# Fewer semaphore increments in the first edge pass, with the gathers paced across a trip

A Trainium2 kernel in raw Bass, reviewed for correctness before it was run.

## The reference

~~~python
import numpy as np
import jax
import jax.numpy as jnp
def _softmax(x, axis=-1):
    return jax.nn.softmax(x, axis=axis)
def _gelu(x):
    return jax.nn.gelu(x, approximate=True)
def _silu(x):
    return jax.nn.silu(x)
def _sigmoid(x):
    return jax.nn.sigmoid(x)
def _layernorm(x, axis=-1, eps=1e-05):
    m = jnp.mean(x, axis=axis, keepdims=True)
    v = jnp.var(x, axis=axis, keepdims=True)
    return (x - m) / jnp.sqrt(v + eps)
def _scatter_add(tgt, idx, src, axis=0):
    return tgt.at[idx].add(src)
def _segment_sum(src, seg, n):
    return jax.ops.segment_sum(src, seg, n)
kernel_name = 'mk_gnn_preln_d4_gnn_r32_810ac8'
def setup_inputs(seed: int=0):
    np.random.seed(seed)
    _w = jnp.asarray
    def _rec_inputs():
        import jax
        import jax.numpy as jnp
        _gk = jax.random.key(seed)
        x = -0.0005121 + 1.001 * jax.random.normal(jax.random.fold_in(_gk, 1), (3125, 64), jnp.float32)
        _s = jax.random.randint(jax.random.fold_in(_gk, 2), (50000,), 0, 3125, jnp.int32)
        _d = jax.random.randint(jax.random.fold_in(_gk, 3), (50000,), 0, 3125, jnp.int32)
        _loop = jnp.arange(3125, dtype=jnp.int32)
        src = jnp.concatenate([_s, _d, _loop])
        dst = jnp.concatenate([_d, _s, _loop])
        _o = jnp.argsort(dst, stable=True)
        src = src[_o]
        dst = dst[_o]
        edge_attr_64 = 0.000241658 + 0.999772 * jax.random.normal(jax.random.fold_in(_gk, 12), (103125, 64), jnp.float32)
        edge_attr_8 = 0.000113954 + 0.49997 * jax.random.normal(jax.random.fold_in(_gk, 13), (103125, 8), jnp.float32)
        edge_weight = jax.random.uniform(jax.random.fold_in(_gk, 15), (103125,), jnp.float32, 0.0, 1.39999)
        return (x, src, dst, edge_attr_64, edge_attr_8, edge_weight)
    x, src, dst, edge_attr_64, edge_attr_8, edge_weight = _rec_inputs()
    def _L0_gnn_setup():
        import jax, jax.numpy as jnp
        import numpy as np
        NEG_SLOPE = 0.2
        LN_EPS = 1e-05
        key = jax.random.key(seed)
        k1, k2, k3, k4 = jax.random.split(key, 4)
        N, E, Din, Dout = (50000, 31250, 64, 64)
        h = jax.random.normal(k1, (N, Din), dtype=jnp.float32)
        edge_index = jax.random.randint(k2, (2, E), 0, N, dtype=jnp.int32)
        W = jax.random.normal(k3, (Dout, Din), dtype=jnp.float32) / np.sqrt(Din)
        a = jax.random.normal(k4, (1, 2 * Dout), dtype=jnp.float32) * 0.1
        ln_gamma = jnp.ones((Dout,), dtype=jnp.float32)
        ln_beta = jnp.zeros((Dout,), dtype=jnp.float32)
        return {'h': h, 'edge_index': edge_index, 'W': W, 'a': a, 'ln_gamma': ln_gamma, 'ln_beta': ln_beta}
    _L0_gnn_all = _L0_gnn_setup()
    _L0_gnn_in = {k: v for k, v in _L0_gnn_all.items() if k in ('W', 'a', 'ln_gamma', 'ln_beta')}
    del _L0_gnn_all
    def _L1_gnn_setup():
        import jax, jax.numpy as jnp
        import numpy as np
        N, K, D, S, B, H = (256, 16, 64, 8, 64, 4)
        E = N * K
        F = D * (1 + S)
        HID = 64
        def _mlp(x, W1, W2, W3):
            h = jax.nn.gelu(x @ W1)
            h = jax.nn.gelu(h @ W2)
            return h @ W3
        key = jax.random.key(seed)
        ks = jax.random.split(key, 12)
        def w(k, shape):
            return jax.random.normal(k, shape, jnp.float32) / np.sqrt(shape[0])
        node_feat = jax.random.normal(ks[0], (N, D), jnp.float32)
        edge_sh = jax.random.normal(ks[1], (E, S), jnp.float32) * 0.5
        edge_inv = jax.random.normal(ks[2], (E, B), jnp.float32)
        edge_weight_cutoff = jax.random.uniform(ks[3], (E,), jnp.float32, 0.05, 1.4)
        edge_src = jax.random.randint(ks[4], (E,), 0, N, jnp.int32)
        edge_dst = jnp.repeat(jnp.arange(N, dtype=jnp.int32), K)
        return {'node_feat': node_feat, 'edge_sh': edge_sh, 'edge_inv': edge_inv, 'edge_weight_cutoff': edge_weight_cutoff, 'Wk1': w(ks[5], (B, HID)), 'Wk2': w(ks[6], (HID, HID)), 'Wk3': w(ks[7], (HID, F)), 'Wv1': w(ks[8], (B, HID)), 'Wv2': w(ks[9], (HID, HID)), 'Wv3': w(ks[10], (HID, F)), 'W_logit': jax.random.normal(ks[11], (2 * D, H), jnp.float32) / np.sqrt(2 * D), 'W_out': jax.random.normal(jax.random.fold_in(key, 99), (F, D), jnp.float32) / np.sqrt(F), 'edge_src': edge_src, 'edge_dst': edge_dst}
    _L1_gnn_all = _L1_gnn_setup()
    _L1_gnn_in = {k: v for k, v in _L1_gnn_all.items() if k in ('Wk1', 'Wk2', 'Wk3', 'Wv1', 'Wv2', 'Wv3', 'W_logit', 'W_out')}
    del _L1_gnn_all
    def _L2_gnn_setup():
        import jax, jax.numpy as jnp
        import numpy as np
        N_NODES = 50000
        N_EDGES = 25000
        F_IN = 64
        CHANNELS = 64
        ATTN_SLOPE = 0.2
        OUT_SLOPE = 0.3
        key = jax.random.key(seed)
        ks = jax.random.split(key, 7)
        x = jax.random.normal(ks[0], (N_NODES, F_IN), dtype=jnp.float32)
        edge_src = jax.random.randint(ks[1], (N_EDGES,), 0, N_NODES, dtype=jnp.int64)
        edge_dst = jax.random.randint(ks[2], (N_EDGES,), 0, N_NODES, dtype=jnp.int64)
        W = jax.random.normal(ks[3], (F_IN, CHANNELS), dtype=jnp.float32) / np.sqrt(F_IN)
        a_src = jax.random.normal(ks[4], (CHANNELS,), dtype=jnp.float32) / np.sqrt(CHANNELS)
        a_dst = jax.random.normal(ks[5], (CHANNELS,), dtype=jnp.float32) / np.sqrt(CHANNELS)
        b = jnp.zeros((CHANNELS,), dtype=jnp.float32)
        return {'x': x, 'W': W, 'a_src': a_src, 'a_dst': a_dst, 'b': b, 'edge_src': edge_src, 'edge_dst': edge_dst}
    _L2_gnn_all = _L2_gnn_setup()
    _L2_gnn_in = {k: v for k, v in _L2_gnn_all.items() if k in ('W', 'a_src', 'a_dst', 'b')}
    del _L2_gnn_all
    def _L3_gnn_setup():
        import jax, jax.numpy as jnp
        import numpy as np
        N_NODES = 3125
        N_EDGES = 100000
        DIM = 64
        key = jax.random.key(seed)
        k1, k2, k3, k4 = jax.random.split(key, 4)
        features = jax.random.normal(k1, (N_NODES, DIM), dtype=jnp.float32)
        attn_w = jax.random.normal(k2, (2 * DIM,), dtype=jnp.float32) / np.sqrt(2 * DIM)
        src = jax.random.randint(k3, (N_EDGES,), 0, N_NODES, dtype=jnp.int32)
        dst = jax.random.randint(k4, (N_EDGES,), 0, N_NODES, dtype=jnp.int32)
        return {'features': features, 'attn_w': attn_w, 'src': src, 'dst': dst}
    _L3_gnn_all = _L3_gnn_setup()
    _L3_gnn_in = {k: v for k, v in _L3_gnn_all.items() if k in ('attn_w',)}
    del _L3_gnn_all
    return {'x': x, 'src': src, 'dst': dst, 'edge_attr_64': edge_attr_64, 'edge_attr_8': edge_attr_8, 'edge_weight': edge_weight, 'L0_gnn_W': _L0_gnn_in['W'], 'L0_gnn_a': _L0_gnn_in['a'], 'L0_gnn_ln_gamma': _L0_gnn_in['ln_gamma'], 'L0_gnn_ln_beta': _L0_gnn_in['ln_beta'], 'L1_gnn_Wk1': _L1_gnn_in['Wk1'], 'L1_gnn_Wk2': _L1_gnn_in['Wk2'], 'L1_gnn_Wk3': _L1_gnn_in['Wk3'], 'L1_gnn_Wv1': _L1_gnn_in['Wv1'], 'L1_gnn_Wv2': _L1_gnn_in['Wv2'], 'L1_gnn_Wv3': _L1_gnn_in['Wv3'], 'L1_gnn_W_logit': _L1_gnn_in['W_logit'], 'L1_gnn_W_out': _L1_gnn_in['W_out'], 'L2_gnn_W': _L2_gnn_in['W'], 'L2_gnn_a_src': _L2_gnn_in['a_src'], 'L2_gnn_a_dst': _L2_gnn_in['a_dst'], 'L2_gnn_b': _L2_gnn_in['b'], 'L3_gnn_attn_w': _L3_gnn_in['attn_w']}
def reference(x, src, dst, edge_attr_64, edge_attr_8, edge_weight, L0_gnn_W, L0_gnn_a, L0_gnn_ln_gamma, L0_gnn_ln_beta, L1_gnn_Wk1, L1_gnn_Wk2, L1_gnn_Wk3, L1_gnn_Wv1, L1_gnn_Wv2, L1_gnn_Wv3, L1_gnn_W_logit, L1_gnn_W_out, L2_gnn_W, L2_gnn_a_src, L2_gnn_a_dst, L2_gnn_b, L3_gnn_attn_w):
    import jax
    import jax.numpy as jnp
    def _L0_gnn_ref(h, edge_index, W, a, ln_gamma, ln_beta):
        import jax, jax.numpy as jnp
        import numpy as np
        NEG_SLOPE = 0.2
        LN_EPS = 1e-05
        N, Dout = (h.shape[0], W.shape[0])
        src, dst = (edge_index[0], edge_index[1])
        hW = h @ W.T
        a1, a2 = (a[0, :Dout], a[0, Dout:])
        s1 = hW @ a1
        s2 = hW @ a2
        e = jax.nn.leaky_relu(s1[src] + s2[dst], NEG_SLOPE)
        m = jax.ops.segment_max(e, src, num_segments=N)
        ex = jnp.exp(e - m[src])
        denom = jax.ops.segment_sum(ex, src, num_segments=N)
        att = ex / denom[src]
        msg = att[:, None] * hW[src]
        h_prime = jnp.zeros_like(hW).at[dst].add(msg)
        x = hW + h_prime
        mu = jnp.mean(x, axis=-1, keepdims=True)
        var = jnp.var(x, axis=-1, keepdims=True)
        return (x - mu) * jax.lax.rsqrt(var + LN_EPS) * ln_gamma + ln_beta
    def _L1_gnn_ref(node_feat, edge_sh, edge_inv, edge_weight_cutoff, Wk1, Wk2, Wk3, Wv1, Wv2, Wv3, W_logit, W_out, edge_src, edge_dst):
        import jax, jax.numpy as jnp
        import numpy as np
        N, K, D, S, B, H = (256, 16, 64, 8, 64, 4)
        E = N * K
        F = D * (1 + S)
        HID = 64
        def _mlp(x, W1, W2, W3):
            h = jax.nn.gelu(x @ W1)
            h = jax.nn.gelu(h @ W2)
            return h @ W3
        n_nodes = node_feat.shape[0]
        n_edges, d = (edge_src.shape[0], node_feat.shape[1])
        s = edge_sh.shape[1]
        x_src = node_feat[edge_src]
        def f(W1, W2, W3):
            tp = (x_src[:, :, None] * edge_sh[:, None, :]).reshape(n_edges, d * s)
            out1 = jnp.concatenate([x_src, tp], axis=-1)
            out2 = _mlp(edge_inv, W1, W2, W3)
            return out1 * out2
        edge_key = f(Wk1, Wk2, Wk3)
        q = node_feat[edge_dst]
        k0 = edge_key[:, :d]
        k1 = edge_key[:, d:].reshape(n_edges, d, s)
        scal = jnp.concatenate([q * k0, jnp.einsum('ed,eds,es->ed', q, k1, edge_sh)], axis=-1)
        edge_logit = scal @ W_logit
        node_logit_max = jax.ops.segment_max(edge_logit, edge_dst, num_segments=n_nodes)
        exp = edge_weight_cutoff[:, None] * jnp.exp(edge_logit - node_logit_max[edge_dst])
        z = jax.ops.segment_sum(exp, edge_dst, num_segments=n_nodes)
        z = jnp.where(z == 0.0, 1.0, z)
        alpha = exp / z[edge_dst]
        edge_v = f(Wv1, Wv2, Wv3)
        edge_v = edge_v.reshape(n_edges, H, F // H) * jnp.sqrt(jax.nn.relu(alpha))[:, :, None]
        edge_v = edge_v.reshape(n_edges, F)
        node_out = jax.ops.segment_sum(edge_v, edge_dst, num_segments=n_nodes)
        return node_out @ W_out
    def _L2_gnn_ref(x, W, a_src, a_dst, b, edge_src, edge_dst):
        import jax, jax.numpy as jnp
        import numpy as np
        N_NODES = 50000
        N_EDGES = 25000
        F_IN = 64
        CHANNELS = 64
        ATTN_SLOPE = 0.2
        OUT_SLOPE = 0.3
        N = x.shape[0]
        h = x @ W
        s_src = h @ a_src
        s_dst = h @ a_dst
        e = jax.nn.leaky_relu(s_src[edge_src] + s_dst[edge_dst], ATTN_SLOPE)
        m = jax.ops.segment_max(e, edge_dst, num_segments=N)
        ex = jnp.exp(e - m[edge_dst])
        denom = jax.ops.segment_sum(ex, edge_dst, num_segments=N)
        alpha = ex / jnp.maximum(denom[edge_dst], 1e-09)
        out = jax.ops.segment_sum(alpha[:, None] * h[edge_src], edge_dst, num_segments=N) + b
        return jax.nn.leaky_relu(out, OUT_SLOPE)
    def _L3_gnn_ref(features, attn_w, src, dst):
        import jax, jax.numpy as jnp
        import numpy as np
        N_NODES = 3125
        N_EDGES = 100000
        DIM = 64
        n = features.shape[0]
        d = features.shape[1]
        a_src, a_dst = (attn_w[:d], attn_w[d:])
        s_src = features @ a_src
        s_dst = features @ a_dst
        e = jax.nn.leaky_relu(s_src[src] + s_dst[dst], negative_slope=0.01)
        emax = jax.ops.segment_max(e, dst, num_segments=n)
        ee = jnp.exp(e - emax[dst])
        denom = jax.ops.segment_sum(ee, dst, num_segments=n)
        alpha = ee / denom[dst]
        h = jax.ops.segment_sum(alpha[:, None] * features[src], dst, num_segments=n)
        return jax.nn.elu(h)
    edge_index = jnp.stack([src, dst])
    h = jnp.maximum(_layernorm(x, axis=-1), 0.0)
    x = x + _L0_gnn_ref(h, edge_index, L0_gnn_W, L0_gnn_a, L0_gnn_ln_gamma, L0_gnn_ln_beta)
    h = jnp.maximum(_layernorm(x, axis=-1), 0.0)
    x = x + _L1_gnn_ref(h, edge_attr_8, edge_attr_64, edge_weight, L1_gnn_Wk1, L1_gnn_Wk2, L1_gnn_Wk3, L1_gnn_Wv1, L1_gnn_Wv2, L1_gnn_Wv3, L1_gnn_W_logit, L1_gnn_W_out, src, dst)
    h = jnp.maximum(_layernorm(x, axis=-1), 0.0)
    x = x + _L2_gnn_ref(h, L2_gnn_W, L2_gnn_a_src, L2_gnn_a_dst, L2_gnn_b, src, dst)
    h = jnp.maximum(_layernorm(x, axis=-1), 0.0)
    x = x + _L3_gnn_ref(h, L3_gnn_attn_w, src, dst)
    return x
_drawn_inputs = setup_inputs
def setup_inputs(seed=0):
    import zlib
    import numpy as np
    out = dict(_drawn_inputs(seed))
    spreads = {'L0_gnn_ln_gamma': (1.0, 0.2), 'L0_gnn_ln_beta': (0.0, 0.1), 'L2_gnn_b': (0.0, 0.1)}
    factors = {'L1_gnn_Wk1': 3.424,
     'L1_gnn_Wk2': 3.451,
     'L1_gnn_Wk3': 3.244,
     'L1_gnn_W_logit': 3.356,
     'L2_gnn_a_dst': 8.0,
     'L3_gnn_attn_w': 8.0}
    for name, (base, spread) in spreads.items():
        noise = np.random.default_rng([zlib.crc32(name.encode()), seed]).standard_normal(out[name].shape)
        drawn = base * np.exp(spread * noise) if base else spread * noise
        out[name] = jnp.asarray(drawn.astype(out[name].dtype))
    for name, factor in factors.items():
        out[name] = (out[name] * factor).astype(out[name].dtype)
    return out
~~~

## The kernel before

This version passed the check below.

Parts that the change does not touch are left out, as marked.

~~~python
from contextlib import ExitStack, contextmanager
import concourse.bass as bass
from concourse import mybir
P = 128
N, D, E = 3125, 64, 103125
NB = -(-N // P)
NP = NB * P
W = 808
K = 4
T = W // K
TW = K * P
S = 8
CT = P // S
CN = -(-T // CT)
PAD_SRC, PAD_DST = NP, NP - 1
GE = 512
GN = P * W // GE
G1 = GN - P
KE = GE // P
WD = 20
WN = -(-N // WD)
BW = NB * WD
SL = 360
HALVES = ((0, 14), (14, NB))
PV = NB - 1 + -(-N // 512)
WIDE = 12
PANELS = WN // WIDE
INSIDE = 8
QUARTERS = ((0, 7), (7, 6), (13, 6), (19, 6))
assert GN + WN - 1 <= SL and SL % 8 == 0
COLS = 512
NJ = -(-N // COLS)
CROW = 3126
CSIZE = NP * N
FAR = 1.0e9
BIG = 1.0e30
EPS = 1e-5
HEADS = ((0, 10), (10, 28), (28, 46), (46, 64))
ORDER = (0, 2, 1, 3)
HROWS = NP + P
C_ID, C_SEL, C_NID = 0, P, P + 4 * P
C_AFTER, C_WRAP = C_NID + NB, C_NID + NB + P
C_FOLD = C_WRAP + P
C_ALL = C_FOLD + 16 * K
C_GROUP = C_ALL + COLS
C_END = C_GROUP + 6
# ... lines 47 to 69 left out
def build(nc, x_in, src_in, dst_in, dst_before, dst_after, ea64, ea8, ew, w0, a0, gam, bet, wk1, wk2, wk3, wv1, wv2, wv3,
          wlog, wout, w2, a2s, a2d, b2, aw3, const, out):
    F32, BF16, F16, I32 = mybir.dt.float32, mybir.dt.bfloat16, mybir.dt.float16, mybir.dt.int32
    ALU, ACT, AX = mybir.AluOpType, mybir.ActivationFunctionType, mybir.AxisListType.X
    c_flat = nc.dram_tensor("c_flat", (CSIZE, 1), F32).ap()
    c_rows = c_flat.rearrange("(b p f) o -> b p (f o)", b=NB, p=P)
    c_cols = c_flat.rearrange("(b p f) o -> p b (f o)", b=NB, p=P)
    slots = nc.dram_tensor("slots", (SL * P, BW), F32).ap()
    slots_v = slots.rearrange("(q p s) f -> q p s f", p=P, s=4)
    mask_rows = nc.dram_tensor("mask_rows", (NB, P, N), BF16).ap()
    h_table = nc.dram_tensor("h_table", (HROWS, D), F32).ap()
    placed = nc.dram_tensor("placed", (P * W + NP, D), F32).ap()
    placed_v = placed[0:P * W, :].rearrange("(p c) f -> p (c f)", p=P)
    xs_dump = nc.dram_tensor("xs_dump", (P, W * D), F32).ap()
    sh_rows = nc.dram_tensor("sh_rows", (2, CN, 3 * S, CT * TW), BF16).ap()
    hs_dump = nc.dram_tensor("hs_dump", (T, D, TW), F32).ap()
    run_rows = nc.dram_tensor("run_rows", (P * W, D), F32).ap()
    carry_rows = nc.dram_tensor("carry_rows", (HROWS, D), F32).ap()
    run_v = run_rows.rearrange("(p c) f -> p (c f)", p=P)
    with ExitStack() as ctx:
        def sb(name, shape, dt=F32):
            return ctx.enter_context(nc.sbuf_tensor(name, shape, dt))
        def sem(name):
            return ctx.enter_context(nc.semaphore(name))
# ... lines 94 to 124 left out
        ARENA = 34624
# ... lines 126 to 130 left out
        class Carve:
            def __init__(self):
                self.at = 0
            def __call__(self, cols, dt=F32):
# ... lines 135 to 137 left out
                self.at += words
                return v if dt == F32 else v.bitcast(dt)
        cv = Carve()
        brow = cv(NP)
# ... lines 142 to 171 left out
        NF = 7
# ... lines 173 to 199 left out
        logit = c1(W * 4).rearrange("p (c h) -> p c h", h=4)
        w1, wb = c1(P), c1(P)
        k3 = [c1(D) for _ in range(5)]
        v3 = [c1(P) for _ in range(5)]
# ... lines 204 to 206 left out
        def stage():
            c = Carve()
            c.at = stage_at
            return c
        cw = stage()
        wk3n, wv3n = cw(9 * D), cw(9 * D)
        eat = [cw(TW // 2) for _ in range(2)]
        sht = [cw(TW, BF16) for _ in range(2)]
        ut = [cw(TW // 2) for _ in range(2)]
        h1 = [cw(TW) for _ in range(2)]
        lgt = cw(P)
        h2k = [cw(TW) for _ in range(2)]
# ... lines 219 to 254 left out
        banks = ctx.enter_context(nc.psum_tensor("banks", [P, 8 * COLS], F32))
# ... lines 256 to 284 left out
        masked, maxed = sem("masked"), sem("maxed")
        arg_ready, exp_ready, p_ready, pv_done = (
            sem("arg_ready"), sem("exp_ready"), sem("p_ready"), sem("pv_done"))
        mt_ps, mt_sb, stat_sb, mrow_ps, mrow_sb = (
            sem("mt_ps"), sem("mt_sb"), sem("stat_sb"), sem("mrow_ps"), sem("mrow_sb"))
        ot_sb, agg_ps = sem("ot_sb"), sem("agg_ps")
        act_q, act_a = sem("act_q"), sem("act_a")
        table_out = sem("table_out")
        ea_in = [sem(f"ea_in{i}") for i in range(2)]
        gathered = [sem(f"gathered{i}") for i in range(2)]
        xs_out = [sem(f"xs_out{i}") for i in range(2)]
        hs_out = [sem(f"hs_out{i}") for i in range(2)]
        u_ready, ut_ps, ut_sb = sem("u_ready"), sem("ut_ps"), sem("ut_sb")
        idx_ready = sem("idx_ready")
        sht_in = [sem(f"sht_in{i}") for i in range(2)]
        h1_ps, h1_sb, h2k_ps, h2v_ps, h2k_sb, h2v_sb = (
            sem("h1_ps"), sem("h1_sb"), sem("h2k_ps"), sem("h2v_ps"), sem("h2k_sb"), sem("h2v_sb"))
        tb_ps, bt_sb, half_k, yk_ps, prod_sb, lg_ps, lg_sb = (
            sem("tb_ps"), sem("bt_sb"), sem("half_k"), sem("yk_ps"), sem("prod_sb"), sem("lg_ps"), sem("lg_sb"))
        fold_ps, fold_sb = sem("fold_ps"), sem("fold_sb")
        chain_d, chain_p = sem("chain_d"), sem("chain_p")
        split_in, ot_clear, weights_in = sem("split_in"), sem("ot_clear"), sem("weights_in")
        split_sb, split_out = sem("split_sb"), [sem(f"split_out{i}") for i in range(2)]
        raw_in = [sem(f"raw_in{i}") for i in range(2)]
        tile_in = [sem(f"tile_in{i}") for i in range(2)]
        hidden_in = [sem(f"hidden_in{i}") for i in range(2)]
        xa_sb, xa_ps, xat_sb = sem("xa_sb"), sem("xa_ps"), sem("xat_sb")
        tv_ps, y_ps, dt_sb, vt_sb, msg_ps, msg_sb, msgx_ps, run_sb = (
            sem("tv_ps"), sem("y_ps"), sem("dt_sb"), sem("vt_sb"), sem("msg_ps"), sem("msg_sb"),
            sem("msgx_ps"), sem("run_sb"))
        half_ps = sem("half_ps")
        msgr_sb, pool_steps = sem("msgr_sb"), sem("pool_steps")
# ... lines 317 to 323 left out
        def at(sem_, value, eng):
            if not (isinstance(value, int) and value <= 0):
                eng.wait_ge(sem_, value)
        def fence(eng, go):
            eng.sem_inc(go, 1)
        def panel(g):
            lo = g * WIDE
            n = WIDE if g < PANELS - 1 else WN - lo
            return lo, n, (GN - 1 + lo + n - 1) // 4
        def copied_after(g, i):
            return 4 * (59 + 4 * g) + 1 + 2 * i
        def stored_after(g, i):
            return 4 * (60 + 4 * g + i)
        block = ctx.enter_context(nc.Block())
        def each(first, last, body):
# ... lines 339 to 341 left out
        def _(sp):
            sp.dma_start(walkc, const[:, C_ALL:C_END]).then_inc(walk_in, 16)
            for tile, rows in ((dgi, dst_in), (sgi, src_in)):
                rows = rows.rearrange("p w -> (p w)").rearrange("(g n) -> g n", n=GE)
                sp.dma_start(tile[:, 0, :], rows[0:P, :]).then_inc(walk_in, 16)
                sp.dma_start(tile[0:G1, 1, :], rows[P:GN, :]).then_inc(walk_in, 16)
            rows = dst_before.rearrange("p w -> (p w)").rearrange("(g n) -> g n", n=GE)
            with nc.allow_non_contiguous_dma(reason="one number of each group"):
                sp.dma_start(last_dst[:, 0:1], rows[0:P, 0:1]).then_inc(walk_in, 16)
                sp.dma_start(last_dst[0:G1, 1:2], rows[P:GN, 0:1]).then_inc(walk_in, 16)
            sp.dma_start(cst[:, :], const[:, 0:C_ALL]).then_inc(consts, 16)
            sp.dma_start(srci[:, :], src_in).then_inc(loaded, 16)
# ... lines 354 to 405 left out
            barrier(sp, 1)
            def load_pass(rows, tiles, arrived, used, base):
                n = len(tiles)
                def one(b, r, quarter=None, half=None):
                    if not (isinstance(b, int) and b < n):
                        sp.wait_ge(used, b + (base + 1 - n))
                        if not isinstance(b, int):
                            fence(sp, sp_go)
                    sp.dma_start(tiles[r % n], rows[bass.ds(b, 1), :, :].rearrange("o p f -> (o p) f")).then_inc(arrived[r % n], 16)
                for b in range(n):
                    one(b, b)
# ... lines 417 to 450 left out
            for k in range(2):
                r = slice(k * D, (k + 1) * D)
                sp.dma_start(w1[r, 0:D], wk1).then_inc(wloaded, 16)
                sp.dma_start(w1[r, D:P], wv1).then_inc(wloaded, 16)
                sp.dma_start(wb[0:D, r], wk2).then_inc(wloaded, 16)
                sp.dma_start(wk3n[r, :], wk3).then_inc(wloaded, 16)
                sp.dma_start(wv3n[r, :], wv3).then_inc(wloaded, 16)
                sp.dma_start(wl[r, 0, 0, 4 * k:4 * k + 4], wlog[D:2 * D, :]).then_inc(wloaded, 16)
                sp.dma_start(wl[r, 0, 1, 4 * k:4 * k + 4], wlog[0:D, :]).then_inc(wloaded, 16)
            sp.dma_start(wb[D:P, 0:D], wv2).then_inc(wloaded, 16)
            for k in range(2):
                sp.dma_start(wo[4 + k][k * D:(k + 1) * D, :], wout[0:D, :]).then_inc(wloaded, 16)
# ... lines 463 to 470 left out
            def p1_components(t, par):
                for k in range(2):
                    sp.dma_start(sht[par][D * k:D * k + 3 * S, :], sh_rows[0, t // CT, :, t % CT * TW:(t % CT + 1) * TW]).then_inc(sht_in[par], 16)
            def p1_rows(t, par, n):
                sp.wait_ge(gathered[par], n)
                sp.dma_start(xs_dump[:, bass.ds(t * (K * D), K * D)], xs[par]).then_inc(xs_out[par], 16)
            def p1_value(t, par):
                sp.wait_ge(h2v_sb, t + 1)
                sp.dma_start(hs_dump[bass.ds(t, 1), :, :].rearrange("o d n -> (o d) n"), h2v[par][0:D, :]).then_inc(hs_out[par], 16)
            full = K * 16
            def p1_turn(t, par, n, more=True):
                p1_rows(t, par, n)
                if more:
                    sp.wait_ge(u_ready, t + 1)
                    p1_first(t + 2, par)
                    sp.wait_ge(h1_ps, t + 1)
                    p1_load(t + 2, par)
                if t > 1:
                    sp.wait_ge(tb_ps, t * 4 - 4)
                    p1_components(t, par)
                if t:
                    p1_value(t - 1, 1 - par)
            for par in range(2):
                p1_load(par, par)
            sp.wait_ge(h_ready, 4)
            sp.dma_start(h_table[0:NP, :].rearrange("(b p) f -> p b f", p=P), h[:, :, :]).then_inc(table_out, 16)
            store_components(0)
            components_stored(0)
            for par in range(2):
                p1_components(par, par)
            sp.wait_ge(placed_out, 16 * NB)
            for par in range(2):
                p1_first(par, par)
            for t in range(T):
                c = t // CT + 1
                if t % CT == CT - 3 and c < CN:
                    store_components(c)
                    if c + 1 < CN:
                        load_components(c + 1)
                if t % CT == 0 and t:
                    components_stored(c - 1)
                p1_turn(t, t % 2, (t // 2 + 1) * full, t + 2 < T)
# ... lines 513 to 561 left out
        def _(pool):
# ... lines 563 to 591 left out
            pool.wait_ge(agg_ps, 4)
            for v in (wb, wl, k3[4], wo[4], wo[5], sht[0], sht[1]):
                z = pool.memset(v, 0.0)
            z.then_inc(setup_p, 1)
            for b in range(NB):
                if b in (0, HALVES[1][0]):
                    pool.wait_ge(h_ready, 3 if b == 0 else 4)
                pool.indirect_dma_start(out=placed, out_offset=bass.IndirectOffsetOnAxis(ap=start_i[:, b:b + 1], axis=0),
                                        in_=h[:, b, :], in_offset=None).then_inc(placed_out, 16)
            pool.wait_ge(table_out, 32)
            pool.indirect_dma_start(out=seed[:, :], out_offset=None, in_=h_table,
                                    in_offset=bass.IndirectOffsetOnAxis(ap=dsti[:, 0:1], axis=0)).then_inc(seed_in, 16)
            def p1_gather(t, par, n):
                if n is not None:
                    pool.wait_ge(xs_out[par], n * 16)
                    pool.wait_ge(u_ready, t - 1)
                pool.wait_ge(idx_ready, t + 1)
                if not isinstance(t, int):
                    fence(pool, pool_go)
                for k in range(K):
                    pool.indirect_dma_start(out=xs[par][:, k * D:(k + 1) * D], out_offset=None, in_=h_table,
                                            in_offset=bass.IndirectOffsetOnAxis(ap=gidx[par][:, k:k + 1], axis=0)).then_inc(gathered[par], 16)
            p1_gather(0, 0, None)
            p1_gather(1, 1, None)
            for i in range((T - 2) // 2):
                for r in range(2):
                    p1_gather(i * 2 + (2 + r), r, i + 1)
            barrier(pool, 2)
            barrier(pool, 3)
            for v in sht2:
                z = pool.memset(v, 0.0)
            z.then_inc(setup_p, 1)
            summing = Steps(pool, pool_steps)
            summing.do(pool.memset(run[1], 0.0))
            def p2_run(t, par):
                pool.wait_ge(msgr_sb, t + 1)
# ... lines 628 to 662 left out
        def _(pe):
            pe.wait_ge(setup_d, 3)
            def over_groups(dest, left, right):
                for h, n in enumerate((P, G1)):
                    last = pe.matmul(dest, left(h, n), right[h][0:n, :], start=h == 0, stop=h == 1)
                return last
            def select(bank, of, k):
                over_groups(ps[bank][:, 0:SL], lambda h, n: of[0:n, h, k * P:(k + 1) * P], chosen).then_inc(key_ps, 1)
# ... lines 671 to 693 left out
            for i in range(SL // 8 - 1):
                for j in range(8):
                    step(i * 8 + (8 + j), j % 4)
                    if i * 8 + 8 + j == 18:
                        pe.wait_ge(consts, 16)
                        pe.wait_ge(setup_d, 4)
                        pe.matmul(ps[0][:, 0:P], ones[:, :], diag0, start=True, stop=True).then_inc(setup_a, 1)
                    if i * 8 + 8 + j == 154:
                        pe.wait_ge(counted, 1)
                        pe.matmul(ps[3][:, 0:NB], cst[:, C_AFTER:C_AFTER + P], upto[:, 1:NB + 1], start=True, stop=False)
                        pe.matmul(ps[3][:, 0:NB], cst[:, C_WRAP:C_WRAP + P], upto[:, 0:NB], start=False, stop=True).then_inc(shifted, 1)
            pe.wait_ge(summed, SL)
            pe.wait_ge(wloaded, 16 * 11)
# ... lines 707 to 709 left out
            pe.wait_ge(setup_d, 5)
            pe.matmul(ps[3][0:D, 0:2], wtmp[:, 0, :], vtmp[:, 0, :], start=True, stop=True)
            pe.matmul(ps[4][0:D, 0:2], wtmp[:, 2, :], vtmp[:, 1, :], start=True, stop=True).then_inc(setup_a, 1)
            pe.wait_ge(setup_d, 6)
            def node_stage(k, layer):
# ... lines 715 to 721 left out
                for b in range(NB):
                    last = pe.matmul(ps[b // 7][:, (b % 7) * (D + 2):(b % 7 + 1) * (D + 2)], ht[:, b * P:(b + 1) * P], main[:, k, :],
                                     start=True, stop=True)
                    if b % 7 == 6 or b == NB - 1:
                        last.then_inc(proj_ps, 1)
                for j in range(NJ) if k == 0 else ():
                    if j == 4:
                        pe.wait_ge(proj_sb, 4)
                    n = min(COLS, NP - j * COLS)
                    pe.matmul(ps[(4 + j) % 8][:, 0:n], vrep[:, :], ht[:, j * COLS:j * COLS + n], start=True, stop=True).then_inc(brow_ps, 1)
            def sums(base, rows):
                def body(b, par, i):
                    pe.wait_ge(p_ready, b + (base + 1))
                    if not isinstance(b, int):
                        fence(pe, pe_go)
                    for j in range(NJ):
                        n = min(COLS, N - j * COLS)
                        last = pe.matmul(ps[j][0:rows, 0:n], proj[:, b, 2:rows + 2] if base else lw[par][:, :], ptile[par][:, j * COLS:j * COLS + n],
                                         start=b == 0, stop=b == NB - 1)
                        if b == NB - 1 or j == NJ - 1:
# ... lines 742 to 747 left out
                body(NB - 1, 0, None)
            def back(k, rows):
                for b in range(NB):
                    if b % 4 == 0:
                        pe.wait_ge(ot_sb, NJ * k + b // 4 + 1)
                    if b == NB - 1:
                        pe.wait_ge(ot_clear, k + 1)
                    last = pe.transpose(ps[b // 7][:, (b % 7) * rows:(b % 7 + 1) * rows], ot[0:rows, b * P:(b + 1) * P], ident[0:rows, 0:rows])
                    if b % 7 == 6 or b == NB - 1:
                        last.then_inc(agg_ps, 1)
            node_stage(0, 0)
            pe.wait_ge(proj_sb, 4)
            barrier(pe, 1)
            sums(0, D)
            back(0, D)
            pe.wait_ge(weights_in, 1)
            def p1_turned(t):
                pe.wait_ge(sht_in[t % 2], (t // 2 + 1) * 32)
                for j in range(2):
                    at(bt_sb, t * 4 + j - 1, pe)
                    tb(t, j)
            def tb(t, j):
                rows = slice(D * (j % 2), D * (j % 2 + 1))
                pe.matmul(ps[5 + j % 2][:, :], sel[rows, j, :], sht[t % 2][rows, :], start=True, stop=True).then_inc(tb_ps, 1)
            def kmm(t, j):
                pe.wait_ge(bt_sb, t * 4 + j + 1)
                for k in range(2):
                    last = pe.matmul(ps[7][k * D:(k + 1) * D, 0:TW // 2], k3[j], bt[j][:, k * (TW // 2):(k + 1) * (TW // 2)], start=j == 0, stop=j == 3)
                return last
            def p1_second(t):
                pe.wait_ge(h1_sb, t + 1)
                at(h2k_sb, t, pe)
                at(h2v_sb, t, pe)
                pe.matmul(ps[3][:, :], wb[0:D, :], h1[t % 2][0:D, :], start=True, stop=True).then_inc(h2k_ps, 1)
                pe.matmul(ps[4][:, :], wb[D:P, :], h1[t % 2][D:P, :], start=True, stop=True).then_inc(h2v_ps, 1)
            def p1_hidden(t):
                pe.wait_ge(ea_in[t % 2], (t // 2 + 1) * 16)
                at(h1_sb, t, pe)
                at(ut_sb, t - 1, pe)
                at(fold_sb, (t - 5) // 4, pe)
                for k in range(2):
                    last = pe.matmul(ps[1 + k][:, 0:TW // 2], w1[k * D:(k + 1) * D, :], eat[t % 2][k * D:(k + 1) * D, :], start=True, stop=True)
                last.then_inc(h1_ps, 1)
            def p1_logits(t):
                pe.wait_ge(prod_sb, t + 1)
                at(lg_sb, t // 4, pe)
                for g in range(2):
                    for o in range(2):
                        part = 2 * g + o
                        last = pe.matmul(ps[0][32 * part:32 * part + 32, 0:P], wl[:, t % 4, o, :], prod[t % 2][:, o * (TW // 2) + g * P:o * (TW // 2) + (g + 1) * P],
                                         start=t % 4 == 0, stop=t % 4 == 3 or t == T - 1)
                last.then_inc(lg_ps, 1)
            def p1_fold(k):
                pe.wait_ge(lg_sb, k + 1)
                at(fold_sb, k, pe)
                pe.matmul(ps[2][:, TW // 2:TW // 2 + 16 * K], lgt, cst[:, C_FOLD:C_FOLD + 16 * K], start=True, stop=True).then_inc(fold_ps, 1)
            def p1_transpose(t):
                pe.wait_ge(u_ready, t + 1)
                at(ut_sb, t, pe)
                for g in range(2):
                    last = pe.transpose(ps[1][:, TW // 2 + g * P:TW // 2 + (g + 1) * P], u[t % 2][:, g * P:(g + 1) * P], ident)
                last.then_inc(ut_ps, 1)
            def p1_half(t):
                at(prod_sb, t, pe)
                pe.wait_ge(h2k_sb, t + 1)
                for k in range(2):
                    pe.matmul(ps[7][k * D:(k + 1) * D, TW // 2:TW], k3[4], h2k[t % 2][:, k * (TW // 2):(k + 1) * (TW // 2)], start=True, stop=True)
                kmm(t, 0)
                kmm(t, 1).then_inc(half_k, 1)
            def edge(t):
                return 0 <= t < T
            def group_done(t):
                return edge(t) and (t % 4 == 3 or t == T - 1)
            for t in range(-1, T + 4):
                if edge(t + 1):
                    p1_hidden(t + 1)
                if edge(t - 1):
                    p1_turned(t - 1)
                if edge(t):
                    p1_second(t)
                if edge(t - 2):
                    kmm(t - 2, 2)
                    kmm(t - 2, 3).then_inc(yk_ps, 1)
                if edge(t - 3):
                    p1_logits(t - 3)
                pe.wait_ge(h1_sb, min(t + 2, T))
                if group_done(t - 4):
                    p1_fold((t - 4) // 4)
                if edge(t):
                    p1_transpose(t)
                if edge(t - 1):
                    for j in (2, 3):
                        pe.wait_ge(bt_sb, (t - 1) * 4 + j - 1)
                        tb(t - 1, j)
                    p1_half(t - 1)
            barrier(pe, 2)
            def flip(n, out_rows, src, cols):
                pe.wait_ge(chain_d, n)
                pe.transpose(out_rows, src, ident[0:cols, 0:cols]).then_inc(chain_p, 1)
            flip(1, ps[0][0:4, 0:P], repl[:, 0:4], P)
            flip(2, ps[1][0:4, 0:P], repl[:, 4:8], P)
            for k in range(4):
                flip(3 + 2 * k, ps[2][0:4, 0:P], tail4[:, :], P)
                lo = 0 if k % 2 == 0 else 1
                flip(4 + 2 * k, ps[3][:, 0:4], chainr[0:4, lo:lo + P], 4)
            barrier(pe, 3)
            def p2_basis(t, j):
                at(dt_sb, t * 4 if j < 2 else t * 4 + 2, pe)
                rows = slice(D * (j % 2), D * (j % 2 + 1))
                pe.matmul(ps[3 + j % 2][:, :], sel[rows, j, :], sht2[t % 2][rows, :], start=True, stop=True).then_inc(tv_ps, 1)
            def p2_value(t, j):
                at(vt_sb, t * 5 - 1 if j < 2 else t * 5 + 2, pe)
                rows = slice(j % 2 * D, (j % 2 + 1) * D)
                pe.matmul(ps[5 + j % 2][:, :], v3[j][rows, :], hv[t % 2][rows, :], start=True, stop=True).then_inc(y_ps, 1)
            def p2_own(t):
                at(vt_sb, t * 5, pe)
                for half in range(2):
                    last = pe.matmul(ps[1][half * D:(half + 1) * D, 0:TW // 2], v3[4][:, 0:D],
                                     hv[t % 2][:, half * (TW // 2):(half + 1) * (TW // 2)], start=True, stop=True)
                last.then_inc(y_ps, 1)
            def p2_message(j):
                for k in range(2):
                    if j < 4:
                        last = pe.matmul(ps[2][k * D:(k + 1) * D, 0:TW // 2], wo[j], vt[j][:, k * (TW // 2):(k + 1) * (TW // 2)], start=j == 0, stop=False)
                    else:
                        last = pe.matmul(ps[2][k * D:(k + 1) * D, 0:TW // 2], wo[4 + k], vt[4], start=False, stop=True)
                return last
            def p2_turned(t):
                pe.wait_ge(xa_sb, t + 1)
# ... lines 877 to 920 left out
            for k, layer in enumerate((2, 3)):
# ... lines 922 to 928 left out
                for i in range(2):
                    pe.wait_ge(stat_sb, 2 * k + i + 1)
                    for b in range(NB):
                        bank = NJ * i + b // 4
                        if bank >= 8 and b % 4 == 0:
                            pe.wait_ge(mrow_sb, NJ * k + bank - 7)
                        last = pe.transpose(ps[bank % 8][:, (b % 4) * P:(b % 4 + 1) * P], stat[:, 2 + i, b:b + 1].to_broadcast([P, P]), ident)
# ... lines 936 to 942 left out
        def _(act):
# ... lines 944 to 947 left out
            def node_stage(k):
# ... lines 949 to 952 left out
                for j in range(NJ) if k == 0 else ():
                    n = min(COLS, NP - j * COLS)
                    act.wait_ge(brow_ps, j + 1)
                    act.activation(brow[:, j * COLS:j * COLS + n], ps[(4 + j) % 8][:, 0:n], ACT.Copy).then_inc(brow_sb, 1)
            def evac(k, rows):
                for j in range(NJ):
                    n = min(COLS, N - j * COLS)
                    act.wait_ge(pv_done, PV * k + NB + j)
                    act.activation(ot[0:rows, j * COLS:j * COLS + n], ps[j][0:rows, 0:n], ACT.Copy).then_inc(ot_sb, 1)
            act.wait_ge(left_go, 1)
            def distance(s, r):
# ... lines 964 to 1000 left out
            def l0_mask(b, r, quarter, half):
                act.wait_ge(c4_in[r], quarter * 16 + 16)
                if not (isinstance(b, int) and b < 2):
                    act.wait_ge(row_maxed, b - 1)
                    act.wait_ge(mask_out[r % 2], half * 16)
# ... lines 1006 to 1022 left out
            l0_score(1, 1)
            l0_turn(0, 0, 0, 0)
            l0_turn(1, 1, 0, 0)
            each(2, NB - 3, l0_turn)
            l0_exp(NB - 3, (NB - 3) % 4)
            l0_score(NB - 1, (NB - 1) % 4)
            l0_exp(NB - 2, (NB - 2) % 4)
            l0_exp(NB - 1, (NB - 1) % 4)
            evac(0, D)
            for part in range(2):
                deviation(3 + 2 * part, part)
                deviation(4 + 2 * part, part)
            act.wait_ge(setup_p, 1)
            def p1_hidden(t):
                act.wait_ge(h1_ps, t + 1)
                at(h2v_ps, t - 1, act)
                act.activation(h1[t % 2].rearrange("p (k n) -> p k n", k=2), banks[:, COLS:3 * COLS].rearrange("p (k n) -> p k n", k=2)[:, :, 0:TW // 2],
                               ACT.Gelu_apprx_tanh).then_inc(h1_sb, 1)
            def p1_second(t, par):
                act.wait_ge(h2k_ps, t + 1)
                at(bt_sb, t * 4 - 4, act)
                at(half_k, t - 1, act)
                act.activation(h2k[par], ps[3][:, :], ACT.Gelu_apprx_tanh).then_inc(h2k_sb, 1)
                act.wait_ge(h2v_ps, t + 1)
                at(hs_out[par], t // 2 * 16, act)
                act.activation(h2v[par][0:D, :], ps[4][0:D, :], ACT.Gelu_apprx_tanh).then_inc(h2v_sb, 1)
            def keep_logits(t):
                act.wait_ge(lg_ps, t + 1)
                at(fold_ps, t // 4, act)
                act.activation(lgt, ps[0][:, 0:P], ACT.Copy).then_inc(lg_sb, 1)
            def keep_folded(k):
                n = min(4, T - 4 * k) * K
                act.wait_ge(fold_ps, k + 1)
                act.activation(logit[:, 4 * k * K:4 * k * K + n, :].rearrange("p c h -> p (c h)"), ps[2][:, TW // 2:TW // 2 + n * 4], ACT.Copy).then_inc(fold_sb, 1)
            def p1_turned(t, par):
                act.wait_ge(ut_ps, t + 1)
                at(prod_sb, t - 1, act)
                act.activation(ut[par], ps[1][:, TW // 2:TW], ACT.Copy).then_inc(ut_sb, 1)
            def group_done(t):
                return 0 <= t < T and (t % 4 == 3 or t == T - 1)
            for t in range(-1, T + 4):
                if 0 <= t + 1 < T:
                    p1_hidden(t + 1)
                if 0 <= t < T:
                    p1_second(t, t % 2)
                if group_done(t - 3):
                    keep_logits(t - 3)
                if 0 <= t < T:
                    p1_turned(t, t % 2)
                if group_done(t - 4):
                    keep_folded((t - 4) // 4)
            barrier(act, 2)
# ... lines 1075 to 1144 left out
        def _(dve):
            st = Steps(dve, dve_steps)
            do, ran, settle = st.do, st.ran, st.settle
            V = nc.vector
# ... lines 1149 to 1181 left out
            dve.wait_ge(consts, 16)
            ran(V.tensor_copy(out=sel[:, :, :], in_=cst[:, C_SEL:C_SEL + 4 * P].rearrange("p (j m) -> p j m", j=4)))
            settle()
            dve.wait_ge(key_ps, 1)
# ... lines 1186 to 1314 left out
            def bc(v):
                return v.rearrange("p (b o) -> p b o", o=1).to_broadcast([P, v.shape[1], D])
            def norm(src, dest, n, part, relu=0):
                r = slice(*HALVES[part])
# ... lines 1319 to 1388 left out
            l0_back(NB - 1, (NB - 1) % 4)
            def collect(k, rows, part):
                for g in (0, 1) if part == 0 else (2, 3):
                    n = min(7, NB - 7 * g)
                    dve.wait_ge(agg_ps, 4 * k + g + 1)
                    ran(V.tensor_copy(out=agg[:, 7 * g:7 * g + n, 0:rows], in_=ps[g][:, 0:n * rows].rearrange("p (b f) -> p b f", b=n)))
                settle()
            def row_bc(v):
                return v.rearrange("p (o f) -> p o f", o=1)
            def clear_tail(k):
                dve.wait_ge(pv_done, PV * (k + 1))
# ... lines 1400 to 1411 left out
            def split_step(c, i):
                r = c % 2
                if i == 0:
                    dve.wait_ge(raw_in[r], 16 * (c // 2 + 1))
                    at(split_out[r], 16 * 6 * (c // 2), dve)
                    ran(V.tensor_tensor(square[r], raw[r], raw[r], ALU.mult))
                    return
                v = (square if i < 5 else raw)[r]
                high, mid, low = (p[r] for p in parts[0 if i < 5 else 1])
                settle()
                if i % 4 == 1:
                    ran(V.tensor_copy(out=high, in_=v))
                elif i % 4 == 2:
                    ran(V.tensor_tensor(v, v, high, ALU.subtract))
                elif i % 4 == 3:
                    ran(V.tensor_copy(out=mid, in_=v))
                elif i == 4:
                    ran(V.tensor_tensor(low, v, mid, ALU.subtract))
                else:
# ... lines 1431 to 1446 left out
            def fill(t, par, c):
                if c == 0:
                    before, keep = (seed[:, :], None) if isinstance(t, int) and t == 0 else (xd[1 - par][:, (K - 1) * D:K * D], 0)
                    if keep is None:
                        return V.tensor_copy(out=xd[par][:, 0:D], in_=before)
                else:
                    before = xd[par][:, (c - 1) * D:c * D]
                return V.scalar_tensor_tensor(xd[par][:, c * D:(c + 1) * D], before, same_prev[:, bass.ds(t * K + c, 1)],
                                              first[par][:, c * D:(c + 1) * D], ALU.mult, ALU.add)
            def both(t, par, n):
                dve.wait_ge(gathered[par], n)
                at(ut_ps, t - 1, dve)
                V.tensor_tensor(u[par], xs[par], xd[par], ALU.mult).then_inc(u_ready, 1)
            def indices(t, par):
                V.tensor_copy(out=gidx[par][:, :], in_=srci[:, bass.ds(t * K, K)]).then_inc(idx_ready, 1)
            def times(t, j):
                dve.wait_ge(tb_ps, t * 4 + j + 1)
                dve.wait_ge(h2k_sb, t + 1)
                at(half_k if j < 2 else yk_ps, t, dve)
                V.tensor_tensor(bt[j], ps[5 + j % 2][:, :], h2k[t % 2], ALU.mult).then_inc(bt_sb, 1)
            def product(t, par):
                dve.wait_ge(yk_ps, t + 1)
                dve.wait_ge(ut_sb, t + 1)
                at(lg_ps, t - 1, dve)
                V.tensor_tensor(prod[par].rearrange("p (o n) -> p o n", o=2), ps[7].rearrange("p (o n) -> p o n", o=2),
                                ut[par].rearrange("p (o n) -> p o n", o=1).to_broadcast([P, 2, TW // 2]), ALU.mult).then_inc(prod_sb, 1)
            def p1(t):
                heavy, late, front, q = 0 <= t - 1 < T, 0 <= t - 2 < T, t + 1 < T, (t + 1) % 2
                if heavy:
                    times(t - 1, 0)
                    times(t - 1, 1)
                if front:
                    dve.wait_ge(first_in[q], ((t + 1) // 2 + 1) * 16)
                    ran(fill(t + 1, q, 0))
                if late:
                    product(t - 2, t % 2)
                if front:
                    settle()
                    ran(fill(t + 1, q, 1))
# ... lines 1486 to 1502 left out
            for t in range(-1, T + 2):
                p1(t)
                if 0 <= t < (CN - 1) * CT and t % CT < 9:
                    split_step(t // CT + 1, t % CT)
            barrier(dve, 2)
# ... lines 1508 to 1549 left out
            def per_edge(v):
                return v.rearrange("p (c o) -> p c o", o=1).to_broadcast([P, W, 4])
            carry_row = gate_c[:, :]
            ran(V.tensor_tensor_scan(into_m, same_prev[:, :], same_prev[:, :], 1.0, ALU.mult, ALU.min))
# ... lines 1554 to 1608 left out
            for k, layer in enumerate((2, 3)):
# ... lines 1610 to 1612 left out
                def largest(b, r, quarter, half):
# ... lines 1614 to 1617 left out
                    else:
                        V.scalar_tensor_tensor(big_m[:, 0:N], mask4[r], proj[:, b, 0:1], big_m[:, 0:N], ALU.subtract, ALU.max,
                                               reverse0=True).then_inc(maxed, 1)
                each(0, NB, largest)
                settle()
# ... lines 1623 to 1679 left out
_INPUTS = ("x", "src", "dst", "dst_before", "dst_after", "edge_attr_64", "edge_attr_8", "edge_weight",
# ... lines 1681 to 1684 left out
def kernel(**inputs):
    import numpy as np
    import concourse.bacc as bacc
    from concourse.bass_utils import run_bass_kernel_spmd
    def rows(a, fill, shape):
        a = np.asarray(a)
        full = np.full((P * W,) + a.shape[1:], fill, a.dtype)
# ... lines 1692 to 1727 left out
    for name in _INPUTS:
        a = np.ascontiguousarray(arrays[name])
        feed[f"in_{name}"] = a
        args.append(nc.dram_tensor(f"in_{name}", a.shape, mybir.dt.from_np(a.dtype), kind="ExternalInput").ap())
    out = nc.dram_tensor("out", (N, D), mybir.dt.float32, kind="ExternalOutput").ap()
# ... lines 1733 to 1735 left out
~~~

## The change

The change thins out the semaphore traffic of the first edge pass. The four broadcast matmuls of a tile signal in pairs, the two second-layer matmuls share `h2_ps`, and the logit matmuls signal once per group of four tiles. The Vector engine's guard on `prod` then relies on TensorE's program order through `ut_ps`, with `lg_ps` covering the last tile. The four row gathers of each tile are also spaced out by waits on Vector progress, so that they are issued between Vector instructions instead of in one burst.

~~~diff
--- before.py
+++ after.py
@@ -296,10 +296,10 @@
         hs_out = [sem(f"hs_out{i}") for i in range(2)]
         u_ready, ut_ps, ut_sb = sem("u_ready"), sem("ut_ps"), sem("ut_sb")
         idx_ready = sem("idx_ready")
         sht_in = [sem(f"sht_in{i}") for i in range(2)]
-        h1_ps, h1_sb, h2k_ps, h2v_ps, h2k_sb, h2v_sb = (
-            sem("h1_ps"), sem("h1_sb"), sem("h2k_ps"), sem("h2v_ps"), sem("h2k_sb"), sem("h2v_sb"))
+        h1_ps, h1_sb, h2_ps, h2k_sb, h2v_sb = (
+            sem("h1_ps"), sem("h1_sb"), sem("h2_ps"), sem("h2k_sb"), sem("h2v_sb"))
         tb_ps, bt_sb, half_k, yk_ps, prod_sb, lg_ps, lg_sb = (
             sem("tb_ps"), sem("bt_sb"), sem("half_k"), sem("yk_ps"), sem("prod_sb"), sem("lg_ps"), sem("lg_sb"))
         fold_ps, fold_sb = sem("fold_ps"), sem("fold_sb")
         chain_d, chain_p = sem("chain_d"), sem("chain_p")
@@ -485,9 +485,9 @@
                     p1_first(t + 2, par)
                     sp.wait_ge(h1_ps, t + 1)
                     p1_load(t + 2, par)
                 if t > 1:
-                    sp.wait_ge(tb_ps, t * 4 - 4)
+                    sp.wait_ge(tb_ps, t * 2 - 2)
                     p1_components(t, par)
                 if t:
                     p1_value(t - 1, 1 - par)
             for par in range(2):
@@ -608,8 +608,14 @@
                 pool.wait_ge(idx_ready, t + 1)
                 if not isinstance(t, int):
                     fence(pool, pool_go)
                 for k in range(K):
+                    if k == 1:
+                        at(bt_sb, t * 4 - 10, pool)
+                    elif k == 2:
+                        at(prod_sb, t - 3, pool)
+                    elif k == 3:
+                        at(bt_sb, t * 4 - 8, pool)
                     pool.indirect_dma_start(out=xs[par][:, k * D:(k + 1) * D], out_offset=None, in_=h_table,
                                             in_offset=bass.IndirectOffsetOnAxis(ap=gidx[par][:, k:k + 1], axis=0)).then_inc(gathered[par], 16)
             p1_gather(0, 0, None)
             p1_gather(1, 1, None)
@@ -762,14 +768,15 @@
             back(0, D)
             pe.wait_ge(weights_in, 1)
             def p1_turned(t):
                 pe.wait_ge(sht_in[t % 2], (t // 2 + 1) * 32)
-                for j in range(2):
-                    at(bt_sb, t * 4 + j - 1, pe)
-                    tb(t, j)
+                at(bt_sb, t * 4 - 1, pe)
+                tb(t, 0)
+                at(bt_sb, t * 4, pe)
+                tb(t, 1).then_inc(tb_ps, 1)
             def tb(t, j):
                 rows = slice(D * (j % 2), D * (j % 2 + 1))
-                pe.matmul(ps[5 + j % 2][:, :], sel[rows, j, :], sht[t % 2][rows, :], start=True, stop=True).then_inc(tb_ps, 1)
+                return pe.matmul(ps[5 + j % 2][:, :], sel[rows, j, :], sht[t % 2][rows, :], start=True, stop=True)
             def kmm(t, j):
                 pe.wait_ge(bt_sb, t * 4 + j + 1)
                 for k in range(2):
                     last = pe.matmul(ps[7][k * D:(k + 1) * D, 0:TW // 2], k3[j], bt[j][:, k * (TW // 2):(k + 1) * (TW // 2)], start=j == 0, stop=j == 3)
@@ -777,10 +784,10 @@
             def p1_second(t):
                 pe.wait_ge(h1_sb, t + 1)
                 at(h2k_sb, t, pe)
                 at(h2v_sb, t, pe)
-                pe.matmul(ps[3][:, :], wb[0:D, :], h1[t % 2][0:D, :], start=True, stop=True).then_inc(h2k_ps, 1)
-                pe.matmul(ps[4][:, :], wb[D:P, :], h1[t % 2][D:P, :], start=True, stop=True).then_inc(h2v_ps, 1)
+                pe.matmul(ps[3][:, :], wb[0:D, :], h1[t % 2][0:D, :], start=True, stop=True)
+                pe.matmul(ps[4][:, :], wb[D:P, :], h1[t % 2][D:P, :], start=True, stop=True).then_inc(h2_ps, 1)
             def p1_hidden(t):
                 pe.wait_ge(ea_in[t % 2], (t // 2 + 1) * 16)
                 at(h1_sb, t, pe)
                 at(ut_sb, t - 1, pe)
@@ -795,9 +802,10 @@
                     for o in range(2):
                         part = 2 * g + o
                         last = pe.matmul(ps[0][32 * part:32 * part + 32, 0:P], wl[:, t % 4, o, :], prod[t % 2][:, o * (TW // 2) + g * P:o * (TW // 2) + (g + 1) * P],
                                          start=t % 4 == 0, stop=t % 4 == 3 or t == T - 1)
-                last.then_inc(lg_ps, 1)
+                if group_done(t):
+                    last.then_inc(lg_ps, 1)
             def p1_fold(k):
                 pe.wait_ge(lg_sb, k + 1)
                 at(fold_sb, k, pe)
                 pe.matmul(ps[2][:, TW // 2:TW // 2 + 16 * K], lgt, cst[:, C_FOLD:C_FOLD + 16 * K], start=True, stop=True).then_inc(fold_ps, 1)
@@ -835,11 +843,12 @@
                     p1_fold((t - 4) // 4)
                 if edge(t):
                     p1_transpose(t)
                 if edge(t - 1):
-                    for j in (2, 3):
-                        pe.wait_ge(bt_sb, (t - 1) * 4 + j - 1)
-                        tb(t - 1, j)
+                    pe.wait_ge(bt_sb, t * 4 - 3)
+                    tb(t - 1, 2)
+                    pe.wait_ge(bt_sb, t * 4 - 2)
+                    tb(t - 1, 3).then_inc(tb_ps, 1)
                     p1_half(t - 1)
             barrier(pe, 2)
             def flip(n, out_rows, src, cols):
                 pe.wait_ge(chain_d, n)
@@ -1034,21 +1043,20 @@
                 deviation(4 + 2 * part, part)
             act.wait_ge(setup_p, 1)
             def p1_hidden(t):
                 act.wait_ge(h1_ps, t + 1)
-                at(h2v_ps, t - 1, act)
+                at(h2_ps, t - 1, act)
                 act.activation(h1[t % 2].rearrange("p (k n) -> p k n", k=2), banks[:, COLS:3 * COLS].rearrange("p (k n) -> p k n", k=2)[:, :, 0:TW // 2],
                                ACT.Gelu_apprx_tanh).then_inc(h1_sb, 1)
             def p1_second(t, par):
-                act.wait_ge(h2k_ps, t + 1)
+                act.wait_ge(h2_ps, t + 1)
                 at(bt_sb, t * 4 - 4, act)
                 at(half_k, t - 1, act)
                 act.activation(h2k[par], ps[3][:, :], ACT.Gelu_apprx_tanh).then_inc(h2k_sb, 1)
-                act.wait_ge(h2v_ps, t + 1)
                 at(hs_out[par], t // 2 * 16, act)
                 act.activation(h2v[par][0:D, :], ps[4][0:D, :], ACT.Gelu_apprx_tanh).then_inc(h2v_sb, 1)
             def keep_logits(t):
-                act.wait_ge(lg_ps, t + 1)
+                act.wait_ge(lg_ps, t // 4 + 1)
                 at(fold_ps, t // 4, act)
                 act.activation(lgt, ps[0][:, 0:P], ACT.Copy).then_inc(lg_sb, 1)
             def keep_folded(k):
                 n = min(4, T - 4 * k) * K
@@ -1459,16 +1467,19 @@
                 V.tensor_tensor(u[par], xs[par], xd[par], ALU.mult).then_inc(u_ready, 1)
             def indices(t, par):
                 V.tensor_copy(out=gidx[par][:, :], in_=srci[:, bass.ds(t * K, K)]).then_inc(idx_ready, 1)
             def times(t, j):
-                dve.wait_ge(tb_ps, t * 4 + j + 1)
+                dve.wait_ge(tb_ps, t * 2 + j // 2 + 1)
                 dve.wait_ge(h2k_sb, t + 1)
                 at(half_k if j < 2 else yk_ps, t, dve)
                 V.tensor_tensor(bt[j], ps[5 + j % 2][:, :], h2k[t % 2], ALU.mult).then_inc(bt_sb, 1)
             def product(t, par):
                 dve.wait_ge(yk_ps, t + 1)
                 dve.wait_ge(ut_sb, t + 1)
-                at(lg_ps, t - 1, dve)
+                if t > 1 and t + 1 < T:
+                    dve.wait_ge(ut_ps, t + 2)
+                elif t > 1:
+                    dve.wait_ge(lg_ps, (t - 2) // 4 + 1)
                 V.tensor_tensor(prod[par].rearrange("p (o n) -> p o n", o=2), ps[7].rearrange("p (o n) -> p o n", o=2),
                                 ut[par].rearrange("p (o n) -> p o n", o=1).to_broadcast([P, 2, TW // 2]), ALU.mult).then_inc(prod_sb, 1)
             def p1(t):
                 heavy, late, front, q = 0 <= t - 1 < T, 0 <= t - 2 < T, t + 1 < T, (t + 1) % 2
~~~

## The check

The check is the build for the chip, then a run in the instruction-level simulator with its race detector on. The run must end, and the outputs must be finite and agree with the reference within bounds. The ways it can end:

A. it passes
B. a data race: two accesses to the same memory (SBUF, PSUM or DRAM) that nothing orders, a PSUM bank conflict among them
C. a semaphore race: a wait that different increments can meet, or an increment or clear that is not ordered with a wait and can change what the wait sees
D. deadlock or hang: instructions wait on each other for ever, whether the build finds the cycle, the simulator stops, or the run times out
E. NaN or inf turns up in an output or on the way
F. wrong values: finite, but they differ from the reference by more than the check allows
G. a read of memory that was never written or still holds another tile's data, or an access out of bounds
H. the build refuses the kernel: no space, an operand or instruction that the hardware rules do not allow, or a check of the builder such as low-precision accumulation
I. the chip stops the program with an error

## The review, before the run

Constants: W=808, K=4, T=202, CT=16.

**`prod` reuse, the least trusted place.** `product(t)` overwrites `prod[t%2]`, last read by `p1_logits(t-2)`. The old guard was `lg_ps >= t-1`; the new one is `dve.wait_ge(ut_ps, t + 2)`.
- TensorE trip s=t+1 issues `p1_logits(s-3)`, which is tile t-2, and later in the same trip `p1_transpose(s)`, which raises `ut_ps` to t+2. Matmuls finish in program order, as the tensor engine page of the Trainium skill states. The kernel already relies on that in `p1_half` and `kmm(t, 1).then_inc(half_k, 1)`.
- At t=201 there is no transpose 202, so the `elif` waits for `lg_ps >= 199//4+1 = 50`. Tile 199 closes group 49 (199%4==3), so count 50 is exactly its increment.
- Tiles 0 and 1 need no wait, as before.

Deadlock on this wait: `product(t)` runs in Vector trip t+2, after `times(t+1, 0)`. That already waits for the `p1_turned(t+1)` matmuls of TensorE trip t+2, which come after transpose t+1. For t<201 the new wait is therefore already met. For t=201, `p1_logits(199)` needs `prod_sb >= 200`, and `product(199)` is two trips earlier.

**`tb_ps`.** There are two increments per tile.
- `times(t, j)` waits for 2t+1 when j is 0 or 1, and for 2t+2 when j is 2 or 3. Each count is raised by the second matmul of its pair.
- Bank 5 is rewritten after `bt_sb` reaches 4t-1 (next tile) or 4t+1 (same tile). Bank 6 follows at 4t and 4t+2. After renaming, `t * 4 - 3` and `t * 4 - 2` are the old values for tile t-1.
- Of Vector's work, the first pair needs only tile t-1's products and the second pair only `times(t,0)` and `times(t,1)`, so waiting for the whole pair closes no cycle.
- The second increment sits before `p1_half`, so it does not depend on `product(t-1)`, for which `p1_half(t)` waits.
- SP waits for `t * 2 - 2` = 2(t-2)+2, the last `sht[par]` read of tile t-2.

**`h2_ps`.** One increment follows the matmuls into banks 3 and 4. ScalarE waits for t+1 and reads both. TensorE rewrites them after `h2k_sb` and `h2v_sb` reach t. `h1[t%2]` is reused after `h2_ps >= t-1`, meaning both reads of tile t-2 are done. The two matmuls use different row halves, but `p1_hidden` already signals such a pair through its last matmul.

**`lg_ps`.** Tiles 3, 7, …, 199 and 201 give 51 increments. `keep_logits(t)` waits for t//4+1, reaching 51 at t=201. Bank 0 remains guarded by `lg_sb`. `group_done` is defined below `p1_logits` but before the loop that calls it, so the closure resolves.

**Gather pacing.** `p1_gather(t)` now waits for `bt_sb >= 4t-10`, `prod_sb >= t-3` and `bt_sb >= 4t-8`. These are `times(t-3, 1)`, `product(t-4)` and `times(t-3, 3)`, all in Vector trip t-2.
- The consumer `both(t)` belongs to trip t-1, where `front` handles tile t+1 of each trip.
- Trip t-2 needs SP turns only up to t-3 (first rows for t-1, components for t-3, edge input for t-1). None waits for gather t.
- SP turn t, when it prefetches, already waited for `u_ready >= t+1`, which is later than these counts.
- Tiles 0 to 2 give non-positive values, which `at` skips. At t=201 the largest target is 796 of 808.
- The waits on `xs_out`, `u_ready` and `idx_ready` still precede all four gathers, so `xs` and `gidx` reuse is unchanged. `gathered` still gets four increments of 16 per tile.

**Semaphore races.** Each changed compute semaphore has one incrementing engine, in order.

**Shapes, dtypes, numerics.** Every operand and start/stop flag is unchanged. `tb` now returns its matmul, which both `.then_inc` calls need.

Residual risk is a stale count or an old name in the omitted lines; every visible use is converted.

A 90%, B 3%, C 1%, D 4%, E 0.3%, F 0.7%, G 0.3%, H 0.5%, I 0.2%.

Forecast: A

## The result

The version passed the check. It also gave the right result on a Trainium2 chip.

## Why

The version passed the simulator check and gave the right result on the chip. No earlier try or run with a part left out is shown, so what follows rests on reading the code.

**`prod`.** `product(t)` overwrites `prod[t % 2]`, last read by `p1_logits(t - 2)`. In TensorE order, trip t+1 issues `p1_logits(t - 2)` and then `p1_transpose(t + 1)`, which raises `ut_ps` to t+2. So `dve.wait_ge(ut_ps, t + 2)` follows the reads, given that matmuls finish in program order.

For t = 201 there is no tile 202. There `dve.wait_ge(lg_ps, (t - 2) // 4 + 1)` asks for 50. Groups close at tiles 3, 7, …, 199, so tile 199 makes exactly count 50. A count of 49 would name tile 195.

A second wait covers the same hazard. `dve.wait_ge(yk_ps, t + 1)` stands earlier in `product` and is met by `kmm(t, 3)` in TensorE trip t+2, after `p1_logits(t - 2)` in trip t+1. By that reading a slip in the new guard alone would not expose `prod`. Not run.

**`tb_ps`.** A tile now makes two counts instead of four, each on the second matmul of its pair. Waiting for the pair closes no cycle: of Vector's work, the first pair waits for no more than the previous tile's `times`, and the second for no more than `times(t, 0)` and `times(t, 1)`, which precede `times(t, 2)` in Vector order.

All readers had to be rescaled. SP's `sp.wait_ge(tb_ps, t * 2 - 2)` equals 2(t-2)+2, the second pair of tile t-2, which is the last reader of `sht[par]`. The count 2t-3 names the first pair, so this wait would no longer hold the load behind the second pair's reads. Not run.

The old `t * 4 - 4` would hang. In SP order, turn 3 waits before `p1_components(3, 1)`. In TensorE order, `p1_turned(3)` waits for that load before its `tb`. SP would ask for 8, while tiles 0 to 2 give only 6, so each would wait for the other. Not run.

**`h2_ps`.** One count follows the matmul into bank 4. In-order completion means bank 3 is done too. Placed on the first matmul, the count would let ScalarE read bank 4 while it is written. Not run. `at(h2_ps, t - 1, act)` still means that both readers of the old `h1` tile are done.

**`lg_ps`.** Fifty full groups plus the one closed by tile 201 give 51 counts. `act.wait_ge(lg_ps, t // 4 + 1)` reaches 51 at t = 201.

**Gather pacing.** These waits are only added, so they can take away no ordering; the risk is a cycle. `p1_gather(t)` asks for `times(t-3, 1)`, `product(t-4)` and `times(t-3, 3)`, all in Vector trip t-2. The consumer of the gather, `both(t)`, belongs with the `front` work of trip t-1, though its call is in lines left out.

With `t * 4` in place of `t * 4 - 8`, Pool would wait before its fourth gather for `times(t-1, 3)` in Vector trip t. In Vector order that lies behind `both(t)`, which waits for the fourth gather. That would be a deadlock. Not run.

The evidence does not settle whether fewer increments or paced gathers save time, nor which of the orders on `prod` the race detector used.

## On a chip

The orders on `prod` and on bank 3 rest on matmuls completing in program order, which the tensor engine page of the Trainium skill reports from hardware traces, and this version gave the right result on a chip. What the gather pacing does to time on a chip is left open; nothing shown measures it.

## The review in hindsight

The forecast was right. The deciding step was to place each new count in its engine's trip: "TensorE trip s=t+1 issues `p1_logits(s-3)`, which is tile t-2, and later in the same trip `p1_transpose(s)`". The same was done for the gathers: "all in Vector trip t-2" against a consumer in "trip t-1".

There is one omission. The review named the `prod` guard as the least trusted place and ordered it through `ut_ps` and `lg_ps`, and used the `tb_ps` wait of `times(t+1, 0)` to show that the new wait cannot block for t<201. It did not look at `dve.wait_ge(yk_ps, t + 1)`, which stands in `product` itself. That count comes from TensorE trip t+2, one trip after `p1_logits(t-2)`, and so carries the order for every tile, t = 201 included. The SP wait on `tb_ps` depended more on its exact number: the old count would have hung at turn 3.

## What to carry to other kernels

When a semaphore is made to count fewer events, list every waiter on every engine and recompute each number, the last partial group included. One increment on the last of several matmuls covers the earlier ones, because matmuls complete in program order. When waits are added only for pacing, look for a cycle: the awaited work must not depend on the paced work, through any wait or any engine's program order.
